# A change to a kernel

A Trainium2 kernel in raw Bass. Each change is traced through the code before it is run; then its result is given, and at the end why.

## The inputs

From the reference program:

~~~python
kernel_name = 'mk_pixart_seq_d4_seqx_r4_77e580'
~~~

The reference program's inputs, by name, type and shape:

~~~text
x: float32 [4, 1024, 256]
cond_1024: float32 [4, 256]
ctx_1024: float32 [4, 77, 256]
mask_BxS2_ik0: int32 [4, 77]
L0_xcond_ln_gamma: float32 [256]
L0_xcond_ln_beta: float32 [256]
L0_xcond_Wq: float32 [256, 256]
L0_xcond_Wk: float32 [256, 256]
L0_xcond_Wv: float32 [256, 256]
L0_xcond_router_W: float32 [768, 3]
L0_xcond_router_b: float32 [3]
L0_xcond_e_w1: float32 [3, 768, 512]
L0_xcond_e_b1: float32 [3, 512]
L0_xcond_e_w2: float32 [3, 512, 256]
L0_xcond_e_b2: float32 [3, 256]
L0_xcond_gate_w1: float32 [768, 256]
L0_xcond_gate_b1: float32 [256]
L0_xcond_gate_w2: float32 [256, 256]
L0_xcond_gate_b2: float32 [256]
L0_xcond_out_w: float32 [256, 256]
L0_xcond_out_b: float32 [256]
L1_xcond_ln1_g: float32 [256]
L1_xcond_ln1_b: float32 [256]
L1_xcond_ln3_g: float32 [256]
L1_xcond_ln3_b: float32 [256]
L1_xcond_ln2_g: float32 [256]
L1_xcond_ln2_b: float32 [256]
L1_xcond_sa_wq: float32 [256, 256]
L1_xcond_sa_bq: float32 [256]
L1_xcond_sa_wk: float32 [256, 256]
L1_xcond_sa_bk: float32 [256]
L1_xcond_sa_wv: float32 [256, 256]
L1_xcond_sa_bv: float32 [256]
L1_xcond_sa_wo: float32 [256, 256]
L1_xcond_sa_bo: float32 [256]
L1_xcond_ca_wq: float32 [256, 256]
L1_xcond_ca_bq: float32 [256]
L1_xcond_ca_wk: float32 [256, 256]
L1_xcond_ca_bk: float32 [256]
L1_xcond_ca_wv: float32 [256, 256]
L1_xcond_ca_bv: float32 [256]
L1_xcond_ca_wo: float32 [256, 256]
L1_xcond_ca_bo: float32 [256]
L1_xcond_tp_w: float32 [256, 768]
L1_xcond_tp_b: float32 [768]
L1_xcond_w1: float32 [256, 1024]
L1_xcond_b1: float32 [1024]
L1_xcond_w2: float32 [1024, 256]
L1_xcond_b2: float32 [256]
L2_xcond_adaln_w: float32 [256, 1536]
L2_xcond_adaln_b: float32 [1536]
L2_xcond_qkv_w: float32 [256, 768]
L2_xcond_qkv_b: float32 [768]
L2_xcond_sa_proj_w: float32 [256, 256]
L2_xcond_sa_proj_b: float32 [256]
L2_xcond_q_w: float32 [256, 256]
L2_xcond_q_b: float32 [256]
L2_xcond_kv_w: float32 [256, 512]
L2_xcond_kv_b: float32 [512]
L2_xcond_ca_proj_w: float32 [256, 256]
L2_xcond_ca_proj_b: float32 [256]
L2_xcond_fc1_w: float32 [256, 1024]
L2_xcond_fc1_b: float32 [1024]
L2_xcond_fc2_w: float32 [1024, 256]
L2_xcond_fc2_b: float32 [256]
L3_xcond_Wq: float32 [256, 256]
L3_xcond_bq: float32 [256]
L3_xcond_Wkv: float32 [256, 512]
L3_xcond_bkv: float32 [512]
L3_xcond_Wp: float32 [256, 256]
L3_xcond_bp: float32 [256]
L3_xcond_Wss_q: float32 [256, 512]
L3_xcond_bss_q: float32 [512]
L3_xcond_Wss_kv: float32 [256, 512]
L3_xcond_bss_kv: float32 [512]
~~~

## The kernel

This version passes the check below. Parts that the changes do not touch are left out, as marked.

~~~python
from contextlib import ExitStack
import concourse.bass as bass
from concourse import mybir
F32 = mybir.dt.float32
F32R = mybir.dt.float32r
I32 = mybir.dt.int32
ACT = mybir.ActivationFunctionType
ALU = mybir.AluOpType
AX = mybir.AxisListType
P = 128
B, N, D, S = 4, 1024, 256, 77
KC = D // P
NT = N // P
HALF = 512
NH = N // HALF
TPH = HALF // P
HEADS, HD = 16, 16
GH = 4
GROUPS = HEADS // GH
SP_ = S + 1
E, RH = 3, 512
SW = SP_ + E
RM = E * RH // P
GM = D // P
FF = 4 * D
FM = FF // P
STACK = 64
MAXROW = 32
MASKROW = 33
PAIRS = HEADS // 2
NSEL = 2 * 2 * (PAIRS // KC)
SEL = {"q": 0, "k": NSEL // 2}
MASKED = -1.0e30
SCALE = HD ** -0.5
COLS = [("L0_ln_gamma", 2), ("L0_ln_beta", 2), ("L0_e_b1", RM), ("L0_gate_b1", GM),
# ... lines 36 to 39 left out
COL, NCOL = {}, 0
# ... lines 41 to 43 left out
ROWS = ["out_b", "gate_b2", "sa_bo", "tp_b0", "tp_b1", "tp_b2", "ca_bo", "b2", "sa_proj_b", "g_sa", "g_ff",
        "ca_proj_b", "fc2_b", "bp", "router_b"]
ROW = {n: i for i, n in enumerate(ROWS)}
NROW = len(ROWS)
class Marks:
    def __init__(self, known=None):
        self.known, self.count, self.at, self.bank = known, {}, {}, {}
        self.start, self.now = {}, None
    def add(self, sem, step=None, by=1):
        self.count[sem.name] = self.count.get(sem.name, 0) + by
        if step is not None:
            assert (sem.name, self.now, step) not in self.at, step
            self.at[sem.name, self.now, step] = self.count[sem.name]
        return by
    def passes(self, loop):
        for it in range(B):
            self.now = (loop, it)
            for name, n in self.count.items():
                self.start.setdefault((loop, it, name), n)
            yield it
        self.now = None
    def upto(self, loop, it, sem, steps):
        if self.known is None:
            return it + 1
        k = self.known
        if not steps:
            return k.start[loop, it, sem.name]
        return max(k.at[sem.name, (loop, it) if (sem.name, (loop, it), step) in k.at else None, step] for step in steps)
    def put(self, step, bank):
        self.bank[self.now, step] = bank
    def where(self, step):
        return 0 if self.known is None else self.known.bank[self.now, step]
MODULES = [("L1sa", "self"), ("L1ca", "cross"), ("L1mlp", "mlp"), ("L2sa", "self"), ("L2ca", "cross"), ("L2mlp", "mlp"),
           ("L3ca", "cross")]
KIND = dict(MODULES)
def pass_schedule():
    steps = []
    def put(tag, *which):
        steps.extend((tag,) + w for w in which)
    def projections(which, n):
        return [("P", which, c, n) for c in range(KC)]
    def self_lead(tag):
        first = tag == "L1sa"
        put(tag, ("T", 0), *[("load",)] * first, ("P", "q", 0, 0), ("P", "k", 0, 0), ("N", 1), ("T", 1), ("P", "q", 1, 0),
            ("K", "dddd", "q", 0, 0), ("K", "aaaa", "k", 0, 0), ("P", "k", 0, 1), ("P", "q", 0, 1), ("V", 0), ("K", "ddaa", "k", 0, 1), *[("mask",)] * first)
    def self_attention(tag, follow):
        maxima, turn = [], []
        for g in range(GROUPS):
            for n in range(NH):
                scores = [("A", g, n, t, j) for t in range(TPH) for j in range(GH)]
                behind = 1 if (g, n) == (0, 1) else 4
                maxima += turn[:1] + scores[:behind] + turn[1:] + scores[behind:]
                turn = [("both", g, n), ("M", g, n)]
        maxima += turn
        def halves(which, c, n, who="a"):
            return [("K", 2 * who + "--", which, c, n), ("K", "--" + 2 * who, which, c, n)]
        beside = ([("P", "k", 1, 0)] + halves("q", 0, 1) + [("P", "q", 1, 1)] + halves("k", 1, 0) + [("P", "k", 1, 1)]
                  + [w for k in halves("q", 1, 0, "A") + halves("q", 1, 1, "A") for w in (k, None)] + halves("k", 1, 1, "A"))
        taken = 0
        def more(upto):
            nonlocal taken
            while taken < len(maxima) and (maxima[taken][0] != "A" or sum(m[0] == "A" for m in maxima[:taken]) < upto):
                put(tag, maxima[taken])
                taken += 1
        first_slot = GH * TPH
        for i in range(first_slot):
            more(i + 1)
            put(tag, *[w for w in beside[i:i + 1] if w])
        more(first_slot + 1)
        put(tag, *beside[first_slot:], ("add",))
        lead = first_slot + 4
        more(lead)
        lag = 2
        units = [(g, n, kt) for g in range(GROUPS) for n in range(NH) for kt in range(NT)]
        end = len(units)
        turn, waiting = None, []
        for u in range(end + lag):
            upto = lead + min(3 * (u + 1), 2 * (u + 1) + 4)
            if u < end:
                put(tag, *[("S",) + units[u] + (j,) for j in range(2)])
            if u < 3:
                put(tag, ("V", u + 1))
            if u >= lag:
                waiting.append(units[u - lag])
            busy = taken < len(maxima)
            held = turn is not None and busy
            halves_of = waiting[0] if waiting and len(waiting) == 1 and not held and busy and waiting[0][2] else None
            if turn is not None and not held:
                put(tag, ("OT",) + turn)
            if halves_of:
                put(tag, ("PVh",) + halves_of)
            elif waiting and not held:
                put(tag, ("PV",) + waiting.pop(0))
            if u < end:
                if busy:
                    more(upto - 1)
                put(tag, *[("S",) + units[u] + (j,) for j in range(2, GH)])
            if held:
                put(tag, ("OT",) + turn)
            elif waiting:
                put(tag, ("PV",) + waiting.pop(0))
            turn = units[u - lag][:2] if u >= lag and units[u - lag][2] == NT - 1 else None
            if turn is not None:
                assert not waiting
                put(tag, ("O",) + turn)
            if u < end:
                more(upto)
            if u == end - 6:
                put(tag, *[("aT", 0, c) for c in range(KC)])
            elif u in (end - 5, end - 4):
                put(tag, ("o", u - end + 5))
            elif u == end - 3:
                put(follow, ("N", 0))
    def cross_lead(tag, before):
        first, then = projections("q", 0)
        if before:
            put(tag, ("T", 0))
            put(before, ("OT", GROUPS - 1, NH - 1))
            put(tag, ("zero",), *projections("k", 0))
            put(before, *[("aT", NH - 1, c) for c in range(KC)])
            put(tag, ("K", "dddd", "k", 0, 0), first)
            put(before, ("o", 2))
            put(tag, ("K", "aaaa", "k", 1, 0))
            put(before, ("o", 3))
            put(tag, ("N", 1), ("K", "aaaa", "q", 0, 0), then)
        else:
            put(tag, ("T", 0), *projections("k", 0), ("N", 1), first, then, ("T", 1), ("K", "dddd", "k", 0, 0), ("K", "aaaa", "q", 0, 0),
                ("P", "q", 0, 1))
    def cross_attention(tag, follow, before):
        maxima = [("A", i // TPH, n, i % TPH, 0) for n in range(NH) for i in range(GROUPS * TPH)]
        def singles(which, c, n):
            return [("K", "-" * i + "A" + "-" * (PAIRS // KC - 1 - i), which, c, n) for i in range(PAIRS // KC)]
        if before:
            put(tag, *maxima[:4], ("T", 1), *maxima[4:8], ("K", "AAAA", "q", 1, 0), ("P", "q", 0, 1), *maxima[8:10], ("V", 0), ("P", "q", 1, 1))
        else:
            put(tag, *maxima[:2], ("K", "adad", "k", 1, 0), *maxima[2:4], ("K", "AAAA", "q", 1, 0), *maxima[4:6], ("P", "q", 1, 1), *maxima[6:10], ("V", 0))
        put(tag, *maxima[10:14], ("K", "aaaa", "q", 0, 1), *maxima[14:16])
        put(tag, ("add",), ("M", 0, 0))
        for i, k in enumerate(singles("q", 1, 1)):
            put(tag, *maxima[16 + 2 * i:18 + 2 * i], k)
        last = maxima[24:] + [("M", 0, 1)]
        units = [(g, n, 0) for n in range(NH) for g in range(GROUPS)]
        if follow:
            put(follow, ("split", "W1"), ("split", "W2"))
        lag = 2
        for u in range(len(units) + lag):
# ... lines 190 to 193 left out
            if u >= lag:
                put(tag, ("PV",) + units[u - lag], ("O",) + units[u - lag][:2])
            if u < len(units):
                put(tag, ("S",) + units[u] + (2,), *last[4 * u + 2:4 * u + 4])
            if u == GROUPS + lag + 1:
                put(tag, *[("aT", 0, c) for c in range(KC)])
            elif u == GROUPS + lag + 2:
                put(tag, ("o", 0))
        put(tag, ("OT", GROUPS - 1, NH - 1), ("o", 1), *[("aT", NH - 1, c) for c in range(KC)])
        if not follow:
            put(tag, ("out", 0), ("out", 1), ("o", 2), ("o", 3), ("out", 2), ("out", 3))
# ... lines 205 to 208 left out
    def mlp(tag, follow):
        put(follow, *[("context",)] * (follow == "L3ca"))
        put(tag, ("add",), ("up", 1, 0), ("up", 1, 1), *[("up", 1, m) for m in range(2, 5)])
        put(tag, *[("up", 1, m) for m in range(5, FM)], ("o", 0))
        put(follow, *[("cT",)] * (follow == "L3ca"))
        put(tag, ("o", 1))
        put(follow, ("N", 0))
        put(tag, ("o", 2), ("o", 3))
    put(MODULES[0][0], ("begin", 0), ("begin", 1), ("N", 0))
    for i, (tag, kind) in enumerate(MODULES):
        follow = MODULES[i + 1][0] if i + 1 < len(MODULES) else None
        before = MODULES[i - 1][0] if i and MODULES[i - 1][1] == "self" else None
        if kind == "mlp":
            mlp(tag, follow)
# ... lines 223 to 229 left out
PASS = pass_schedule()
HALVED = {k for k in PASS if k[1] == "PVh"}
EXPERT_ORDER = [("H", 0, 0), ("H", 0, 1), ("O", 0, 0), ("H", 0, 2), ("O", 0, 1), ("H", 0, E), ("O", 0, 2), ("H", 1, 0), ("G", 0, 0),
                ("H", 1, 1), ("O", 1, 0), ("H", 1, E), ("O", 1, 1), ("H", 1, 2), ("K", 1, 0), ("G", 1, 0), ("O", 1, 2)]
def stacked(e, lo, hi):
    return slice(STACK * e + lo, STACK * e + hi)
def stack_pairs(who, which, c, n):
    return [(pp, c * (PAIRS // KC) + pp, ("K", which, c * (PAIRS // KC) + pp, n), {"a": "act", "d": "dve"}[w.lower()])
            for pp, w in enumerate(who) if w != "-"]
def stacks_for(tag, engine, g, n):
    return [(tag,) + stack for k in PASS if k[:2] == (tag, "K") for _, pair, stack, by in stack_pairs(*k[2:])
            if by == engine and pair * 2 // GH == g and (k[3] == "k" or k[5] == n)]
def constant_rows(row):
    import numpy as np
    out = np.zeros((P, 1), np.float32)
    out[[row, STACK + row]] = 1.0
    return out
# ... lines 247 to 259 left out
def build(nc, T, M):
    ctx = ExitStack()
    with ctx:
        at = [16512]
        def place(name, shape, dt=F32, offset=None):
            size = 4
            for d in shape[1:]:
                size *= d
            size = -(-size // 32) * 32
            if offset is None:
                offset = at[0]
                at[0] += size
            return nc.alloc_sbuf_tensor_at(name, shape, dt, offset=offset)
        def sem(name):
            return ctx.enter_context(nc.semaphore(name))
# ... lines 275 to 368 left out
        small = place("small", [P, 128])
# ... lines 370 to 396 left out
        ps = ctx.enter_context(nc.psum_tensor("ps", [P, 8, HALF], F32))
        def w256(i, k, n=D):
            return slot[i][:, 512 * k:512 * k + KC * n].rearrange("p (c n) -> p c n", c=KC)
# ... lines 400 to 411 left out
        def col(name, c):
            return cols[:, COL[name] + c:COL[name] + c + 1]
        ATT = {
# ... lines 415 to 423 left out
        SLOT_OF = {"L1sa": slot_loaded[0], "L1ca": slot_loaded[1], "L2sa": slot_loaded[0], "L2ca": slot_loaded[1],
                   "L3ca": slot_loaded[2]}
        SLOT_OF.update(L1mlp=slot_loaded[2], L2mlp=slot_loaded[2])
        LAST_LOAD = {tag: tag if KIND[tag] == "mlp" else (tag, 3) for tag in KIND}
        LN_OF = {"L1sa": "ln1", "L1ca": "ln3", "L1mlp": "ln2", "L2sa": "ln4", "L2ca": "ln5", "L2mlp": "ln6", "L3ca": "ln7"}
        EPS = {"ln1": 1e-5, "ln3": 1e-5, "ln2": 1e-5, "ln4": 1e-6, "ln5": 1e-6, "ln6": 1e-6, "ln7": 1e-5}
        NEXT_LN = {tag: LN_OF[follow] for (tag, _), (follow, _) in zip(MODULES, MODULES[1:])}
        GATED = ("L2sa", "L2mlp")
        ROW_OF = {"L1sa": 0, "L1ca": 1, "L1mlp": 2, "L2sa": 4, "L2ca": 5, "L2mlp": 1, "L3ca": 2}
        GATE_OF = {"L2sa": 3, "L2mlp": 0}
        LOAD_OF = {tag: "second" if tag in ("L2mlp", "L3ca") else "first" for tag in ROW_OF}
        MODULATED = ((("tp", 0, ("tp_b0", "sa_bo")), ("tp", 1, ("tp_b1", "ca_bo"))), (("tp", 2, ("tp_b2", "b2")), ("ada", 2, ("g_sa",))),
                     (("ada", 5, ("g_ff",)),), ((None, 0, ("sa_proj_b",)), (None, 0, ("fc2_b",))))
        ROWS_AT = {"sa_bo": 0, "ca_bo": 1, "b2": 2, "g_sa": 3, "sa_proj_b": 4, "g_ff": 5, "fc2_b": 6}
        LOADED = 16
        def wide(src):
            return src.rearrange("(c p) n -> p c n", p=P)
        UNITS = {tag: [k for k in PASS if k[:2] == (tag, "PV")] for tag in ATT}
        def buffer_of(name):
            tag, _, g, n, kt = name[:5]
            return UNITS[tag].index((tag, "PV", g, n, kt)) % 4
        def whole_of(name):
            same_half = [k for k in PASS if k[:2] == name[:2] and k[4] == name[4]]
            i = same_half.index(name)
            return 2 * name[4] + i % 2, same_half[i - 2] if i >= 2 else None
        def maxima_of(tag, g, n):
            return (n, HEADS, GH * g, ("M", 0, n)) if KIND[tag] == "cross" else ((NH * g + n) % 2, GH, 0, ("M", g, n))
        @block.sync
        def _(sp):
# ... lines 453 to 471 left out
            sp.wait_ge(dve_done, M.upto("experts", 0, dve_done, ("mods",)))
            sp.dma_start(T["rows_of"].rearrange("b o (r d) -> b (o r) d", d=D), staged_rows).then_inc(modulation_stored, LOADED)
            sp.dma_start(T["mods_of"].rearrange("b p m -> p b m"), staged_mods).then_inc(modulation_stored, LOADED)
            sp.wait_ge(modulation_stored, 2 * LOADED)
            sp.wait_ge(x_stored, (1 + 4) * LOADED)
            sp.wait_ge(dve_done, M.upto("experts", B - 1, dve_done, (("ln0", "xh", NT - 1),)))
            sp.dma_start(xin[:], T["x0"][0].rearrange("(t p) d -> p t d", p=P)).then_inc(x_loaded, M.add(x_loaded, None, LOADED))
            sp.wait_ge(mm_done, M.upto("blocks", 0, mm_done, ()))
# ... lines 480 to 482 left out
            for it in M.passes("blocks"):
                def upto(sem, *steps):
                    return M.upto("blocks", it, sem, steps)
# ... lines 486 to 498 left out
                def stack_maxima(tag):
                    for g, n in [(g, n) for g in range(GROUPS) for n in range(NH)] if KIND[tag] == "self" else [(0, 0), (0, 1)]:
# ... lines 501 to 507 left out
                        else:
                            for j in range(GH):
                                sp.dma_start(qs[stacked(j % 2, MAXROW, MAXROW + 1), 2 * g + j // 2, n * HALF:(n + 1) * HALF].bitcast(F32),
                                             mrow[TPH * j:TPH * (j + 1), z * HALF:z * HALF + P]
                                             ).then_inc(maxima_stacked[g][n], M.add(maxima_stacked[g][n], (tag, j - GH + 2), LOADED))
                stack_maxima("L1sa")
                sp.wait_ge(pool_done, upto(pool_done, ("row", "L1sa")))
# ... lines 515 to 543 left out
        def _(pe):
            owner = {}
            ring = [0]
            def mm(out, lhsT, rhs, start=True, stop=True):
                return pe.matmul(out, lhsT, rhs, start=start, stop=stop)
            def take(step, act=None, dve=None, banks=None):
                if banks is None:
                    banks = (ring[0] % 8,)
                    ring[0] += 1
                was = [owner[b] for b in banks if b in owner]
                for b in banks:
                    owner[b] = ("act", act) if act else ("dve", dve)
                M.put(step, banks[0])
                return banks[0], [s for e, s in was if e == "act"], [s for e, s in was if e == "dve"]
            def pick(name, n=P):
                r = ROW[name]
                return ident[0:NROW, r:r + 1].to_broadcast([NROW, n]), rows[:]
            def turn(upto, tag, halves=range(NH)):
                for n in halves:
                    for c in range(KC):
                        b, act_was, dve_was = take((tag, "T", n, c), act=(tag, "hT", n, c))
                        pe.wait_ge(act_done, upto(act_done, *act_was))
                        for i in range(TPH):
                            t = TPH * n + i
                            pe.wait_ge(dve_done, upto(dve_done, (tag, "xh", t), *dve_was))
                            ins = pe.transpose(ps[:, b, i * P:(i + 1) * P], tok[:, t, c * P:(c + 1) * P], ident[:])
                        ins.then_inc(mm_done, M.add(mm_done, (tag, "T", n, c)))
# ... lines 571 to 573 left out
            def before(sem, *steps):
                return M.upto("experts", 0, sem, steps) if steps else 1
            def keys_of(upto, tag, conditions):
                b, act_was, dve_was = take((tag, "kv"), act=(tag, "kv"))
                pe.wait_ge(act_done, upto(act_done, *act_was))
                pe.wait_ge(dve_done, upto(dve_done, *dve_was))
                pe.wait_ge(conditions_loaded, upto(conditions_loaded, conditions))
                pe.wait_ge(experts_loaded["kv"], 2 * LOADED)
                for i, w in enumerate((wk0, wv0)):
                    for c in range(KC):
                        o = (i * KC + c) * SP_
                        for k in range(KC):
                            ins = mm(ps[:, b, o:o + SP_], w[:, k, c * P:(c + 1) * P], ctxT[:, k, :], k == 0, k == KC - 1)
                ins.then_inc(mm_done, M.add(mm_done, (tag, "kv")))
            def queries_of(upto, tag):
                b, act_was, dve_was = take((tag, "a"), act=(tag, "a"))
                pe.wait_ge(act_done, upto(act_done, (tag, "kv"), *act_was))
                pe.wait_ge(dve_done, upto(dve_done, *dve_was))
                pe.wait_ge(experts_loaded["q"], LOADED)
                for c in range(KC):
                    for k in range(KC):
                        ins = mm(ps[:, b, c * SP_:(c + 1) * SP_], wqT[:, k, c * P:(c + 1) * P], kv0T[:, k, :], k == 0, k == KC - 1)
                ins.then_inc(mm_done, M.add(mm_done, (tag, "a")))
# ... lines 597 to 641 left out
            for it in M.passes("experts"):
                def upto(sem, *steps):
                    return M.upto("experts", it, sem, steps)
# ... lines 645 to 690 left out
                def evidence(n, m, b):
                    mm(ps[:, b, :], u0[0:S, m * P:(m + 1) * P], wT[0:S, n * HALF:(n + 1) * HALF], False, True
                       ).then_inc(mm_done, M.add(mm_done, ("L0", "h", n, m)))
# ... lines 694 to 707 left out
                def gate_output(n):
                    for i2 in range(2):
                        t2 = 2 * n + i2
                        b, act_was, dve_was = take(("L0", "g", t2), dve=("L0", "gb", t2))
                        pe.wait_ge(act_done, upto(act_done, *(("L0", "h", n, RM + c) for c in range(KC)), *act_was))
                        pe.wait_ge(dve_done, upto(dve_done, *dve_was))
                        pe.wait_ge(experts_loaded["out"], LOADED)
                        for i in range(2):
                            tt = slice((2 * i2 + i) * P, (2 * i2 + i + 1) * P)
                            for k in range(KC):
                                ins = mm(ps[:, b, i * D:(i + 1) * D], hidg[:, k, tt], gw2[:, k, :], k == 0, k == KC - 1)
                        ins.then_inc(mm_done, M.add(mm_done, ("L0", "g", t2)))
# ... lines 720 to 735 left out
                for kind, n, e in EXPERT_ORDER:
# ... lines 737 to 743 left out
                    else:
                        keys_of(upto, "next", "experts")
                        queries_of(upto, "next")
                turn(upto, "ln0")
            TAIL = {("OT", (GROUPS - 1, NH - 1)): 0, ("aT", (NH - 1, 0)): 1, ("aT", (NH - 1, 1)): 0, ("o", (2,)): 1, ("o", (3,)): 0}
            USED = [0] * 7
            for it in M.passes("blocks"):
                owner.clear()
                rings = {"small": 0, "single": 0, "wide": 0}
                used = [0] * 7
                asked = {t: 0 for t in KIND}
                def upto(sem, *steps):
                    return M.upto("blocks", it, sem, steps)
                weights_used, entered = set(), set()
                for name in PASS:
# ... lines 759 to 764 left out
                    alone = KIND[tag] != "self"
                    if not alone and tag not in entered:
                        entered.add(tag)
                        used[:] = USED
                    def shared(kind):
                        count = 2 if kind == "A" else 1
                        if TPH * GH <= asked[tag] < GROUPS * NH * TPH * GH:
                            among = (0, 2) if count == 2 else (4, 5, 6)
                        else:
                            count = 2 if kind == "A" else 1
                            among = range(8 - count)
                        asked[tag] += kind == "A"
                        b = min(among, key=lambda i: max(used[i:i + count]))
                        used[b:b + count] = [max(used) + (1 if count == 1 else 3)] * count
                        return tuple(range(b, b + count))
                    def small():
                        if not alone and (kind, step[1:]) in TAIL:
                            b = 6 + TAIL[kind, step[1:]] % 2
                            return b, (b,)
                        if not alone:
                            banks = shared(kind)
                            return banks[0], banks
                        rings["small"] += 1
                        many = kind == "A" or KIND[tag] == "mlp" and kind == "o"
                        b = (0, 1, 6, 7)[rings["small"] % 4] if many else rings["small"] % 2
                        return b, (b,)
                    def single():
                        if not alone:
                            return shared(kind)
                        rings["single"] += 1
                        return (2 + rings["single"] % 4,)
                    if kind in ("P", "V") and tag not in weights_used:
                        weights_used.add(tag)
                        pe.wait_ge(SLOT_OF[tag], upto(SLOT_OF[tag], LAST_LOAD[tag]))
                    if kind in ("begin", "load", "mask", "N", "add", "O", "both", "zero", "context", "out", "split"):
                        continue
                    if kind == "T":
                        n = step[1]
                        for c in range(KC):
                            b, banks = small()
                            _, act_was, dve_was = take((ln, "T", n, c), act=(ln, "hT", n, c), banks=banks)
                            pe.wait_ge(act_done, upto(act_done, *act_was))
# ... lines 807 to 812 left out
                    if kind == "cT":
                        b, banks = small()
                        _, act_was, dve_was = take(name, act="kvT", banks=banks)
                        pe.wait_ge(act_done, upto(act_done, *act_was))
# ... lines 817 to 819 left out
                    elif kind == "P":
                        which, c, n = step[1:]
                        w, rows_in, kn = (wq, hT, HALF) if which == "q" else (wk, src, SP_ if cross else HALF)
                        b, act_was, dve_was = take(name, act=name, banks=single())
                        needed = [(ln, "hT", n, k) for k in range(KC)] if which == "q" or not cross else ["kvT"] * (tag == "L3ca")
                        pe.wait_ge(act_done, upto(act_done, *needed, *act_was))
                        pe.wait_ge(dve_done, upto(dve_done, *dve_was))
# ... lines 827 to 837 left out
                    elif kind == "K":
                        who, which, c, n = step[1:]
                        hi, lo = (qh, ql) if which == "q" else (kh, kl)
                        kn = SP_ if cross and which == "k" else HALF
                        part = slice(n * HALF, n * HALF + kn)
                        masked = tag == "L1ca" and which == "k"
                        stacks = stack_pairs(who, which, c, n)
                        pe.wait_ge(pool_done, upto(pool_done, (tag, "P", which, c, n)))
                        if masked:
                            pe.wait_ge(dve_done, upto(dve_done, "mrowb"))
                        banks = []
                        for pp, pair, stack, by in stacks:
                            b, act_was, dve_was = take((tag,) + stack, banks=single(), **{by: (tag,) + stack})
                            banks.append(b)
                            pe.wait_ge(act_done, upto(act_done, *act_was))
                            pe.wait_ge(dve_done, upto(dve_done, *dve_was))
                            r = slice(0, P) if who.isupper() else slice(2 * HD * pp, 2 * HD * (pp + 1))
                            mm(ps[:, b, 0:kn], sel[r, SEL[which] + pp, :], hi[r, c, part], True, False)
                        for (pp, pair, stack, by), b in zip(stacks, banks):
                            r = slice(0, P) if who.isupper() else slice(2 * HD * pp, 2 * HD * (pp + 1))
                            if masked:
                                mm(ps[:, b, 0:kn], sel[r, NSEL, :], mrowb[r], False, False)
                            mm(ps[:, b, 0:kn], sel[r, SEL[which] + PAIRS // KC + pp, :], lo[r, c, part], False, True
                               ).then_inc(mm_done, M.add(mm_done, (tag,) + stack))
                        continue
                    elif kind == "A":
                        g, n, t, j = step[1:]
                        a, banks = small()
                        _, act_was, dve_was = take(name, dve=name, banks=banks)
                        pe.wait_ge(act_done, upto(act_done, *stacks_for(tag, "act", g, n), *act_was))
                        pe.wait_ge(dve_done, upto(dve_done, *stacks_for(tag, "dve", g, n), *dve_was))
                        tt = slice((TPH * n + t) * P, (TPH * n + t + 1) * P)
                        if cross:
                            for pair in (2 * g, 2 * g + 1):
                                o = pair % 2 * 2 * SP_
                                ins = mm(ps[:, a, o:o + 2 * SP_], qs[:, pair, tt], kz[:, pair])
                        else:
                            pair, i = 2 * g + j // 2, j % 2
                            for e in range(2):
                                r = stacked(e, 0, STACK)
                                ins = mm(ps[:, a + e, :], qs[r, pair, tt], ks[r, pair, i * HALF:(i + 1) * HALF])
                    elif kind == "M":
                        g, n = step[1:]
                        z, w, _, _ = maxima_of(tag, g, n)
                        a, banks = small()
                        _, act_was, dve_was = take(name, act=name, banks=banks)
                        pe.wait_ge(act_done, upto(act_done, *act_was))
                        last = (tag, "A", GROUPS - 1, n, TPH - 1, 0) if cross else (tag, "both", g, n)
                        pe.wait_ge(dve_done, upto(dve_done, last, *dve_was))
                        if cross:
                            for t in range(TPH):
                                ins = pe.transpose(ps[0:w, a, t * P:(t + 1) * P], mx[:, z, t, 0:w], ident[:])
                        else:
                            ins = pe.transpose(ps[0:TPH * GH, a, 0:P], mx[:, z, 0, :], ident[:])
                    elif kind == "S":
                        g, n, kt, j = step[1:]
                        if (kt, j) == (0, 0) and not (cross and g):
                            pe.wait_ge(maxima_stacked[g][n], upto(maxima_stacked[g][n], (tag, 1)))
                        if cross:
                            b = 2 + 2 * (rings["wide"] % 2)
                            rings["wide"] += 1
                            _, act_was, dve_was = take(name, act=name, banks=(b, b + 1))
                        else:
                            b, act_was, dve_was = take(name, act=name, banks=single())
                        pe.wait_ge(act_done, upto(act_done, *act_was))
                        pe.wait_ge(dve_done, upto(dve_done, *dve_was))
                        h = GH * g + j
                        half = slice(n * HALF, (n + 1) * HALF)
                        if cross:
                            for e in range(2):
                                r = stacked(e, 0, STACK) if n * GROUPS + g >= 2 else slice(0, P)
                                ins = mm(ps[0:kw, b + e, :], kz[r, h // 2, e, 0:kw], qs[r, h // 2, half])
                        else:
                            r = stacked(h % 2, 0, STACK)
                            ins = mm(ps[:, b, :], ks[r, h // 2, kt * P:(kt + 1) * P], qs[r, h // 2, half])
                    elif kind in ("PV", "PVh"):
                        g, n, kt = step[1:]
                        full = (tag, "PV", g, n, kt)
                        u = buffer_of(full)
                        halved = (tag, "PVh", g, n, kt) in HALVED
                        cs = slice(0, HALF) if not halved else slice(0, HALF // 2) if kind == "PVh" else slice(HALF // 2, HALF)
                        b, act_was = 7, []
                        if cross:
                            b, act_was, dve_was = take(name, dve=(tag, "O", g, n), banks=(6 + u % 2,))
                            pe.wait_ge(dve_done, upto(dve_done, *dve_was))
                        elif kt == 0:
                            _, act_was, dve_was = take(name, act=(tag, "O", g, n), banks=(7,))
                            pe.wait_ge(dve_done, upto(dve_done, *dve_was))
                        pe.wait_ge(act_done, upto(act_done, (tag, "S", g, n, kt, GH - (2 if cross else 1)), (tag, "V", 0 if cross else kt // 2), *act_was))
                        for j in range(GH):
                            ins = mm(ps[32 * j:32 * j + 32, b, cs], v[0:kw, kt, GH * g + j, :],
                                     probs[0:kw, u, j, cs], kt == 0, cross or kt == NT - 1 and kind == "PV")
                        if kind == "PVh":
                            continue
                    elif kind == "OT":
                        g, n = step[1:]
                        a, banks = small() if cross or asked[tag] == GROUPS * NH * TPH * GH else (7, (7,))
                        _, act_was, dve_was = take(name, dve=(tag, "tok", g, n), banks=banks)
                        pe.wait_ge(act_done, upto(act_done, *[(tag, "O", g, n)] * (not cross), *act_was))
# ... lines 937 to 940 left out
                    elif kind == "aT":
                        n, c = step[1:]
                        a, banks = small()
                        _, act_was, dve_was = take(name, act=name, banks=banks)
                        pe.wait_ge(act_done, upto(act_done, *act_was))
                        pe.wait_ge(dve_done, upto(dve_done, *((tag, "tok", g, n) for g in range(GROUPS)), *dve_was))
                        for i in range(TPH):
                            ins = pe.transpose(ps[:, a, i * P:(i + 1) * P], tok[:, TPH * n + i, c * P:(c + 1) * P], ident[:])
# ... lines 949 to 958 left out
                    elif kind == "o":
                        t2 = step[1]
                        a, banks = small()
                        _, act_was, dve_was = take(name, dve=(tag, "x", t2), banks=banks)
                        if KIND[tag] == "mlp":
# ... lines 964 to 981 left out
        def _(act):
            def load_tokens(it, step=None):
                act.dma_start(xin[:], T["x"][it].rearrange("(t p) d -> p t d", p=P)).then_inc(xin_loaded, M.add(xin_loaded, step, LOADED))
            def load_conditions(it, loop):
                act.dma_start(ctxT[:], T["ctxT"][it].rearrange("(c p) s -> p c s", p=P)
                              ).then_inc(conditions_loaded, M.add(conditions_loaded, None, LOADED))
                act.dma_start(cond[:], T["condT"][it]).then_inc(conditions_loaded, M.add(conditions_loaded, loop, LOADED))
            def affine(upto, tag, gain, shift, n):
                for c in range(KC):
                    act.wait_ge(mm_done, upto(mm_done, (tag, "T", n, c)))
                    src, dst = ps[:, M.where((tag, "T", n, c)), :], hT[:, c, n * HALF:(n + 1) * HALF]
                    if gain is None:
                        ins = act.activation(dst, src, ACT.Copy)
                    else:
                        ins = act.activation(dst, src, ACT.Identity, bias=shift(c), scale=gain(c))
                    ins.then_inc(act_done, M.add(act_done, (tag, "hT", n, c)))
            def affine_split(upto, tag, gain, shift, n):
                half = slice(n * HALF, (n + 1) * HALF)
                for c in range(KC):
                    act.wait_ge(mm_done, upto(mm_done, (tag, "T", n, c)))
                    act.activation(hTh[:, c, half], ps[:, M.where((tag, "T", n, c)), :], ACT.Identity, bias=shift(c), scale=gain(c))
                for c in range(KC):
                    act.activation(whole[:, KC * n + c, :], ps[:, M.where((tag, "T", n, c)), :], ACT.Identity, bias=shift(c),
                                   scale=gain(c)).then_inc(act_done, M.add(act_done, (tag, "hT", n, c)))
# ... lines 1006 to 1008 left out
            act.wait_ge(constants_loaded, 6 * LOADED)
            act.activation(small[:, 127:128], cols[:, 0:1], ACT.Copy).then_inc(act_done, M.add(act_done))
            act.dma_start(T["x0"][B][0:P, 0:P], ident[:]).then_inc(x_stored, M.add(x_stored, None, LOADED))
            def before(sem, *steps):
                return M.upto("experts", 0, sem, steps) if steps else 1
            def keys_of(upto, tag):
                act.wait_ge(mm_done, upto(mm_done, (tag, "kv")))
                b = M.where((tag, "kv"))
                act.activation(kv0T[:], ps[:, b, 0:2 * KC * SP_].rearrange("p (c s) -> p c s", s=SP_), ACT.Copy
                               ).then_inc(act_done, M.add(act_done, (tag, "kv")))
                act.wait_ge(mm_done, upto(mm_done, (tag, "a")))
                b = M.where((tag, "a"))
                act.activation(a0[:, :, 0:SP_], ps[:, b, 0:KC * SP_].rearrange("p (c s) -> p c s", s=SP_), ACT.Copy, scale=D ** -0.5
                               ).then_inc(act_done, M.add(act_done, (tag, "a")))
            def gates(upto, n):
                for t2 in (2 * n, 2 * n + 1):
                    act.wait_ge(dve_done, upto(dve_done, ("L0", "gb", t2)))
                    act.activation(sg[:, t2 % 2], sg[:, t2 % 2], ACT.Tanh, scale=0.5).then_inc(act_done, M.add(act_done, ("L0", "g", t2)))
            def store(upto, it, n):
                for t2 in (2 * n, 2 * n + 1):
                    act.wait_ge(dve_done, upto(dve_done, ("L0", "x", t2)))
                    act.dma_start(T["x0"][it].rearrange("(t p) d -> p t d", p=P)[:, 2 * t2:2 * t2 + 2, :],
                                  x[:, 2 * t2:2 * t2 + 2, :]).then_inc(x_stored, M.add(x_stored, t2, LOADED))
# ... lines 1032 to 1046 left out
                def upto(sem, *steps):
                    return M.upto("experts", it, sem, steps)
# ... lines 1049 to 1099 left out
            GAIN = {"ln1": lambda c: col("L1_ln1_g", c), "ln3": lambda c: col("L1_ln3_g", c), "ln2": lambda c: col("L1_ln2_g", c),
                    "ln4": lambda c: mod[:, 2 + c:3 + c], "ln5": None, "ln6": lambda c: mod[:, 6 + c:7 + c],
                    "ln7": lambda c: mod3[:, c:c + 1]}
            SHIFT = {"ln1": lambda c: col("L1_ln1_b", c), "ln3": lambda c: col("L1_ln3_b", c), "ln2": lambda c: col("L1_ln2_b", c),
                     "ln4": lambda c: mod[:, c:c + 1], "ln5": None, "ln6": lambda c: mod[:, 4 + c:5 + c],
                     "ln7": lambda c: mod3[:, 2 + c:3 + c]}
            GELU = {"L1mlp": (ACT.Gelu, "L1_b1"), "L2mlp": (ACT.Gelu_apprx_tanh, "L2_fc1_b")}
            for it in M.passes("blocks"):
                def upto(sem, *steps):
                    return M.upto("blocks", it, sem, steps)
                for name in PASS:
# ... lines 1111 to 1193 left out
                    elif kind == "O" and not cross:
                        g, n = step[1:]
                        act.wait_ge(mm_done, upto(mm_done, (tag, "PV", g, n, NT - 1), *[(tag, "OT", g - 1, n)] * (g > 0)))
                        act.activation(ow[:, n * HALF:(n + 1) * HALF], ps[:, 7, :], ACT.Copy).then_inc(act_done, M.add(act_done, name))
                    elif kind == "aT":
# ... lines 1199 to 1218 left out
        def _(dve):
            def stats(upto, tag, t, src):
                dve.bn_stats(st[:, t, :], src[:, t, :]).then_inc(dve_done, M.add(dve_done, (tag, "st", t)))
            def spread(upto, tag, h, eps):
                tt = slice(TPH * h, TPH * h + TPH)
                dve.wait_ge(dve_done, upto(dve_done, (tag, "st", TPH * h + TPH - 1)))
                dve.memset(ve[:, tt], 0.0)
                for t in range(TPH * h, TPH * h + TPH):
                    dve.bn_aggr(mv[:, t, :], st[:, t, :]).then_inc(dve_done, M.add(dve_done, (tag, "ag", t)))
                dve.wait_ge(dve_done, upto(dve_done, (tag, "ag", TPH * h + TPH - 1)))
                dve.tensor_scalar(ve[:, tt], mv[:, tt, 1], eps, None, ALU.add).then_inc(dve_done, M.add(dve_done, (tag, "ve", h)))
            def normalise(upto, tag, h, src):
                dve.wait_ge(pool_done, upto(pool_done, (tag, "rstd", h)))
                for t in range(TPH * h, TPH * h + TPH):
                    dve.tensor_scalar(tok[:, t, :], src[:, t, :], mv[:, t, 0:1], rstd[:, t:t + 1], ALU.subtract, ALU.mult
                                      ).then_inc(dve_done, M.add(dve_done, (tag, "xh", t)))
# ... lines 1235 to 1240 left out
            def before(sem, *steps):
                return M.upto("experts", 0, sem, steps) if steps else 1
# ... lines 1243 to 1288 left out
            for it in M.passes("experts"):
                def upto(sem, *steps):
                    return M.upto("experts", it, sem, steps)
                for n in range(NH):
                    tt = slice(TPH * n, TPH * n + TPH)
                    both = ps[:, M.where(("L0", "s", n)), 0:TPH * SW].rearrange("p (t s) -> p t s", s=SW)
                    dve.wait_ge(mm_done, upto(mm_done, ("L0", "s", n)))
                    dve.tensor_copy(lg[:, tt], both[:, :, SP_:]).then_inc(dve_done, M.add(dve_done, ("L0", "lt0", n)))
                    dve.tensor_reduce(nmx[:, tt], both[:, :, 0:S], AX.X, ALU.max, negate=True).then_inc(dve_done, M.add(dve_done, ("L0", "nmx", n)))
                for n in range(NH):
                    tt = slice(TPH * n, TPH * n + TPH)
# ... lines 1300 to 1326 left out
                def so_far(t):
                    return acc[t % TPH // 2][:, t % 2, :]
                def start(n):
                    if n:
                        dve.wait_ge(dve_done, upto(dve_done, ("L0", "x", 1)))
                    else:
                        dve.wait_ge(dve_done, upto(dve_done, ("L0", "p")))
                    for e in range(E):
                        for t in range(TPH * n, TPH * n + TPH):
                            if e:
                                dve.wait_ge(dve_done, upto(dve_done, ("L0", "base", t, e - 1)))
                            dve.scalar_tensor_tensor(so_far(t), b2o[e][:], lg[:, t, e:e + 1], so_far(t) if e else rrow[:], ALU.mult, ALU.add
                                                     ).then_inc(dve_done, M.add(dve_done, ("L0", "base", t, e)))
                def accumulate(n, e, i2):
                    b = M.where(("L0", "O", n, e, i2))
                    dve.wait_ge(mm_done, upto(mm_done, ("L0", "O", n, e, i2)))
                    for i in range(2):
                        t = TPH * n + 2 * i2 + i
                        dve.wait_ge(dve_done, upto(dve_done, ("L0", "acc", n, e - 1, i2) if e else ("L0", "base", t, E - 1)))
                        ins = dve.scalar_tensor_tensor(so_far(t), ps[:, b, i * D:(i + 1) * D], lg[:, t, e:e + 1], so_far(t), ALU.mult, ALU.add)
                    ins.then_inc(dve_done, M.add(dve_done, ("L0", "acc", n, e, i2)))
                def gates(n):
                    for i2 in range(2):
                        t2 = 2 * n + i2
                        dve.wait_ge(mm_done, upto(mm_done, ("L0", "g", t2)))
                        if n:
                            dve.wait_ge(dve_done, upto(dve_done, ("L0", "x", i2)))
                        dve.tensor_tensor(sg[:, i2], ps[:, M.where(("L0", "g", t2)), :].rearrange("p (i d) -> p i d", i=2),
                                          grow[:].unsqueeze(1).to_broadcast([P, 2, D]), ALU.add).then_inc(dve_done, M.add(dve_done, ("L0", "gb", t2)))
                def finish(n, i2):
                    t2 = 2 * n + i2
                    xx, aa = x[:, 2 * t2:2 * t2 + 2, :], acc[i2][:]
                    dve.wait_ge(act_done, upto(act_done, ("L0", "g", t2)))
                    dve.wait_ge(dve_done, upto(dve_done, ("L0", "acc", n, E - 1, i2)))
                    dve.scalar_tensor_tensor(sg[:, i2], sg[:, i2], 1.0, aa, ALU.add, ALU.mult
                                             ).then_inc(dve_done, M.add(dve_done, ("L0", "sg", t2)))
                    dve.wait_ge(dve_done, upto(dve_done, ("L0", "sg", t2)))
                    if t2 == 0:
                        dve.wait_ge(residual_loaded, upto(residual_loaded, "x"))
                    dve.scalar_tensor_tensor(xx, sg[:, i2], 0.5, xx, ALU.mult, ALU.add
                                             ).then_inc(dve_done, M.add(dve_done, ("L0", "x", t2)))
# ... lines 1368 to 1394 left out
            for it in M.passes("blocks"):
                def upto(sem, *steps):
                    return M.upto("blocks", it, sem, steps)
                turned = []
                for name in PASS:
# ... lines 1400 to 1474 left out
                    elif kind == "both":
                        g, n = step[1:]
                        z = maxima_of(tag, g, n)[0]
                        if NH * g + n >= 2:
                            dve.wait_ge(mm_done, upto(mm_done, (tag, "M", g - 1, n)))
                        dve.wait_ge(dve_done, upto(dve_done, (tag, "A", g, n, TPH - 1, GH - 1)))
                        dve.tensor_tensor(mx[:, z, 0, :].rearrange("p (c e t) -> p t c e", t=TPH, e=2), mxh[:, z, :, :, 0, :], mxh[:, z, :, :, 1, :], ALU.min
                                          ).then_inc(dve_done, M.add(dve_done, (tag, "both", g, n)))
                    elif kind == "O" and cross:
                        g, n = step[1:]
                        dve.wait_ge(mm_done, upto(mm_done, (tag, "PV", g, n, 0), *[(tag, "OT", g - 2, n)] * (g > 1)))
                        dve.tensor_copy(ow[:, g % 2 * HALF:(g % 2 + 1) * HALF], ps[:, M.where((tag, "PV", g, n, 0)), :]
                                        ).then_inc(dve_done, M.add(dve_done, name))
# ... lines 1488 to 1501 left out
        def _(pool):
            def rsqrt(upto, tag, h):
                tt = slice(TPH * h, TPH * h + TPH)
                pool.wait_ge(dve_done, upto(dve_done, (tag, "ve", h)))
                pool.tensor_tensor(rstd[:, tt], ve[:, tt], nhalf[:, tt], ALU.pow).then_inc(pool_done, M.add(pool_done, (tag, "rstd", h)))
            def split_tokens(upto, tag, lo, n):
                half = slice(n * HALF, (n + 1) * HALF)
                for c in range(KC):
                    pool.wait_ge(act_done, upto(act_done, (tag, "hT", n, c)))
                    pool.tensor_tensor(lo[:, c, half], whole[:, KC * n + c, :], hTh[:, c, half].bitcast(F32), ALU.subtract
                                       ).then_inc(pool_done, M.add(pool_done, (tag, "lo", n, c)))
            pool.wait_ge(dve_done, 1)
            def before(sem, *steps):
                return M.upto("experts", 0, sem, steps) if steps else 1
# ... lines 1516 to 1520 left out
                def upto(sem, *steps):
                    return M.upto("experts", it, sem, steps)
# ... lines 1523 to 1533 left out
            for it in M.passes("blocks"):
                def upto(sem, *steps):
                    return M.upto("blocks", it, sem, steps)
                for name in PASS:
# ... lines 1538 to 1546 left out
                    elif kind == "add":
                        if tag == "L1sa":
                            for t2 in range(4):
                                pool.wait_ge(out_stored[t2], upto(out_stored[t2]))
                        pool.wait_ge(dve_done, upto(dve_done, (ln, "xh", NT - 1)))
                        pool.wait_ge(rows_loaded, upto(rows_loaded, LOAD_OF[tag]))
                        pool.tensor_tensor(x[:], xin[:] if tag == "L1sa" else x[:], row[ROW_OF[tag]][:].unsqueeze(1).to_broadcast([P, NT, D]), ALU.add
# ... lines 1554 to 1561 left out
                    elif kind == "split":
                        w, hi, lo, loaded = (W1, W1h, W1l, slot_loaded[2]) if step[1] == "W1" else (W2, W2h, W2l, slot_loaded[3])
                        pool.wait_ge(loaded, upto(loaded, tag))
                        if step[1] == "W1":
                            before = MODULES[[m for m, _ in MODULES].index(tag) - 2][0]
                            pool.wait_ge(mm_done, upto(mm_done, (before, "S", GROUPS - 1, NH - 1, NT - 1, GH - 1)))
                        pool.tensor_tensor(hi[:], w, zero.unsqueeze(2).to_broadcast(w.shape), ALU.add).then_inc(pool_done, M.add(pool_done, name + ("hi",)))
                        pool.wait_ge(pool_done, upto(pool_done, name + ("hi",)))
# ... lines 1570 to 1577 left out
_OUT = (B, N, D)
def kernel(**inputs):
# ... lines 1580 to 1582 left out
    def given(name):
        for full in (name, name.replace("_", "_xcond_", 1)):
            if full in inputs:
                return np.asarray(inputs[full])
        raise KeyError(name)
    def again(a):
        return np.concatenate([a, a[B - 1:B]])
# ... lines 1590 to 1611 left out
    def program(marks):
        nc = bacc.Bacc("TRN2", target_bir_lowering=False, num_devices=1)
        T = {n: nc.dram_tensor(f"in_{n}", a.shape, mybir.dt.from_np(a.dtype), kind="ExternalInput").ap() for n, a in arrays.items()}
        T["x0"] = nc.dram_tensor("x_after_block0", (B + 1, N, D), F32, kind="Internal").ap()
        T["rows_of"] = nc.dram_tensor("rows_of_batches", (B, 1, 7 * D), F32, kind="Internal").ap()
        T["mods_of"] = nc.dram_tensor("modulation_of_batches", (B, P, 16), F32, kind="Internal").ap()
        T["out"] = nc.dram_tensor("out", _OUT, F32, kind="ExternalOutput").ap()
        build(nc, T, marks)
        return nc
# ... lines 1621 to 1626 left out
~~~

## The check

Each version is built for the chip and then run in the instruction-level simulator with its race detector on. The run must end, and the outputs must be finite and agree with the reference within bounds. A version can fail by a data race, a semaphore race, a deadlock, NaN or inf, wrong values, a read of memory that it has not written, or a refusal by the build. The simulator fills memory that was never written with NaN and refuses most reads of bytes that still belong to an earlier tile.

## Change 1, to the kernel above

~~~diff
--- before.py
+++ after.py
@@ -93,7 +93,7 @@
                 scores = [("A", g, n, t, j) for t in range(TPH) for j in range(GH)]
                 behind = 1 if (g, n) == (0, 1) else 4
                 maxima += turn[:1] + scores[:behind] + turn[1:] + scores[behind:]
-                turn = [("both", g, n), ("M", g, n)]
+                turn = [("both", g, n)] + [("M", g, n)] * (g == 0)
         maxima += turn
         def halves(which, c, n, who="a"):
             return [("K", 2 * who + "--", which, c, n), ("K", "--" + 2 * who, which, c, n)]
@@ -118,7 +118,7 @@
         end = len(units)
         turn, waiting = None, []
         for u in range(end + lag):
-            upto = lead + min(3 * (u + 1), 2 * (u + 1) + 4)
+            upto = lead + min(3 * (u + 1), 2 * (u + 1) + 8)
             if u < end:
                 put(tag, *[("S",) + units[u] + (j,) for j in range(2)])
             if u < 3:
@@ -130,7 +130,13 @@
             halves_of = waiting[0] if waiting and len(waiting) == 1 and not held and busy and waiting[0][2] else None
             if turn is not None and not held:
                 put(tag, ("OT",) + turn)
-            if halves_of:
+            rows_of = [m[1:] for m in maxima if m[0] == "both"][2 * u // NT // 2 + 1:][:1] if u % NT == 3 and u > NT else []
+            if rows_of:
+                assert ("both",) + rows_of[0] in maxima[:taken], (u, rows_of)
+                put(tag, ("M",) + rows_of[0])
+            if rows_of:
+                pass
+            elif halves_of:
                 put(tag, ("PVh",) + halves_of)
             elif waiting and not held:
                 put(tag, ("PV",) + waiting.pop(0))
@@ -142,6 +148,9 @@
                 put(tag, ("OT",) + turn)
             elif waiting:
                 put(tag, ("PV",) + waiting.pop(0))
+                if u >= end:
+                    while waiting:
+                        put(tag, ("PV",) + waiting.pop(0))
             turn = units[u - lag][:2] if u >= lag and units[u - lag][2] == NT - 1 else None
             if turn is not None:
                 assert not waiting
@@ -879,7 +888,7 @@
                     elif kind == "M":
                         g, n = step[1:]
                         z, w, _, _ = maxima_of(tag, g, n)
-                        a, banks = small()
+                        a, banks = small() if cross or g == 0 else (7, (7,))
                         _, act_was, dve_was = take(name, act=name, banks=banks)
                         pe.wait_ge(act_done, upto(act_done, *act_was))
                         last = (tag, "A", GROUPS - 1, n, TPH - 1, 0) if cross else (tag, "both", g, n)
~~~

### Trace

1. The diff, hunk by hunk.
 - Hunk 1: `maxima` keeps `("M", g, n)` only for g == 0; `both` stays for all eight (g, n).
 - Hunk 2: the pace of score steps, `upto`, changes from `+ 4` to `+ 8`.
 - Hunk 3: `rows_of` emits M from the unit loop at u % 8 == 3, u > 8, and takes the place of the first PV/PVh of that trip.
 - Hunk 4: at u >= end, the remaining `waiting` units are drained.
 - Hunk 5: on PE, M of g > 0 in self modules writes bank 7 (`(7, (7,))`) instead of `small()`. Semaphores touched: act_done, dve_done and mm_done.

2. Hunks 1 and 3, coverage. NT = 8, end = 64, lag = 2. The index is `2 * u // NT // 2 + 1`. For u = 11: 22//8 = 2, //2 = 1, index 2, which is (1,0). For u = 19, 27, 35, 43, 51 the indices are 3, 4, 5, 6, 7, the last being (3,1). For u = 59 the index is 8 and the slice is empty. So every (g, n) gets exactly one M, and the `Marks.add` assertion against duplicates is not met. The first S of index i is unit 8i, and its M is at u = 8(i-1)+3, so M precedes the S that needs it. Coverage is complete.

3. Does the new assertion hold? lead = 16 + 4 = 20. The `more(upto)` at the end of trip u brings the A count to 20 + min(3(u+1), 2(u+1)+8), and takes any non-A step that follows. Before u = 11 (end of u = 10) this is 20 + 30 = 50, and both(1,0) follows the 48th A. Before u = 19: 66 against 64. Before u = 27: 82 against 80. Before u = 51: 130, so all 128 are taken. The assertion passes at every M.

4. `mx` reuse: `both` waits on `(tag, "M", g - 1, n)` for index >= 2. both(2,0), index 4, follows 80 A's, which is at u = 25; M(1,0) is at u = 11. both(3,1) comes at u = 49, after M(2,1) at u = 35. Each wait points backward on PE, so no cycle arises here.

5. Hunk 5: bank 7 is also where PV accumulates (`b, act_was = 7, []`). Can M land inside an accumulation? First trip of interest:
 - End of u = 9: unit 7 has kt = 7, so `turn` = (0,0) and O is put.
 - u = 10: A's remain (count 48 after u = 9), so busy and held are both true. No first PV; after the S steps, OT goes out and the `elif waiting` is skipped. waiting = [8].
 - u = 11: waiting = [8, 9]; M(1,0) is put and PV skipped; after S 2..3, PV of unit 8 (kt = 0) is put.
 So the order is OT, M, PV kt=0. M's take finds `("dve", tok)` as the owner of 7 from OT, waits on it, and sets the owner to act M; PV kt=0 then waits on M's evacuation. This trip closes cleanly. At u = 12, waiting = [9, 10] and both are popped, so the drain is restored.

6. That order depends on `held`, thus on `busy = taken < len(maxima)`, at u = 8i + 2. The A counts at the end of the preceding trip:
 - u = 18, after 17: 64, busy.
 - u = 26, after 25: 80, busy.
 - u = 34, after 33: 20 + 68 + 8 = 96, busy.
 - u = 42, after 41: 112, busy.
 - u = 50, after 49: 20 + min(150, 108) = 128.
 The total is GROUPS * NH * TPH * GH = 4*2*4*4 = 128. After the 128th A, the loop also takes the trailing both(3,1), as it is not an A. With hunk 1 no M follows it. Hence taken == len(maxima), and busy is False at u = 50. With the old `+ 4` the count there was 124, still busy.

7. Trip u = 50 by hand. `turn` = (2,1), set at u = 49 because unit 47 has kt = 7. held = False. waiting = [48]; unit 48 is (3,0,0). `if turn is not None and not held` puts OT(2,1). rows_of is empty since 50 % 8 = 2. halves_of is None as busy is False. `elif waiting and not held` puts PV(3,0,0). The later `elif waiting` finds nothing.
 Trip u = 51: S 0..1 of unit 51, waiting = [49], then rows_of = (3,1) and M(3,1) is put, followed by S 2..3 and PV(3,0,1).
 So here M follows PV kt=0 and sits before kt = 1..7.

8. What does PE do at that M? At PV(3,0,0), `take(name, act=(tag, "O", g, n), banks=(7,))` sets owner[7] = ("act", (tag,"O",3,0)). Could another take replace that owner before M? The steps between are S of units 50 and 51. asked is 128, so `shared` takes its else branch, `range(8 - count)` = 0..6. OT(2,1) came before PV, and used small(), also 0..6. Owner 7 stands.
 M(3,1) then runs `take(name, act=name, banks=(7,))`, gets act_was = [(tag,"O",3,0)], and executes `pe.wait_ge(act_done, upto(act_done, *act_was))`. In the pass with known marks, this is the act_done count after O(3,0).

9. When does ACT reach that count? The O branch does `act.wait_ge(mm_done, upto(mm_done, (tag, "PV", g, n, NT - 1), ...))`, with (g,n) = (3,0): PV(3,0,7), unit 55, is put at u = 57. That PV sits after M(3,1) in PE's own stream. PE is stopped at the wait in front of M and cannot issue it; ACT cannot pass O(3,0). The O increment is the one that brings act_done to the awaited value, and ACT's stream follows PASS order. PE waits on ACT and ACT on PE: a closed cycle, on every schedule, first met in L1sa of batch 0.

10. Would the wrong data show instead? M would overwrite partitions 0..15, columns 0..127 of bank 7, and a transpose there disturbs has_written bits, as the Trainium skill's PSUM page says of a clear over bank × quadrant. The wait stands before the transpose, so that write is never issued.

11. Hunk 4: after the last maxima no unit is held, so waiting holds at most one unit at u = 64 and 65; the drain adds nothing. `assert not waiting` at u = 9, 17, ... 65 holds, as waiting is emptied at u = 12 and similar trips. The build of the schedule therefore completes. stack_maxima and ACT's M evacuation are partly left out; the cycle does not need them.

12. Weighing: no assertion fires, and the earlier M steps at u = 11 to 43 are ordered by their waits. M(3,1) at u = 51 comes inside the (3,0) accumulation because `+ 8` ends the scores one trip too early, and its wait names a copy that depends on later PE work. The forecast is a hang.

Verdict before the run: it deadlocks (chance of passing: 4 in 100).

### Result

The version deadlocked.

~~~text
DeadlockException: Deadlock detected!
simulate(): machine quiescent with 13 timeline(s) still parked — deadlock:
  Core 0: PE waits for ACT, ACT waits for PE.
  Core 0: PE is stuck at I-5807 (EventSemaphore, just before kernel.py:900): act_done (Sem101) is 472 and must be >= 500. ACT I-31608 (Activation, kernel.py:1186) would add 1, but comes 1 instruction after I-31607, where ACT is stuck; 3086 more instructions would add to it.
  Core 0: ACT is stuck at I-31607 (EventSemaphore, just before kernel.py:1186): mm_done (Sem100) is 705 and must be >= 706. PE I-5808 (Matmult, kernel.py:900) would add 1, but comes 1 instruction after I-5807, where PE is stuck; 5219 more instructions would add to it.
  Core 0: PL
~~~

## Trying a fix

Steps 6 to 9 found it, except that ACT likely parks at M(3,1)'s own evacuation, since line 900's transpose supplies mm_done 706. PE's 500 is 472 plus that copy, 26 score steps and O(3,0). `busy` must last through trip 50. The message is cut at `PL`.

~~~diff
--- before.py
+++ after.py
@@ -119,5 +119,5 @@
         turn, waiting = None, []
         for u in range(end + lag):
-            upto = lead + min(3 * (u + 1), 2 * (u + 1) + 8)
+            upto = lead + min(3 * (u + 1), 2 * (u + 1) + 6)
             if u < end:
                 put(tag, *[("S",) + units[u] + (j,) for j in range(2)])
~~~

With `+ 6`, 126 scores precede trip 50, so `held` delays PV(3,0,0) until after M(3,1). Trip 50 ends at 128 with `both` taken, so the assertion holds. At every M trip 8k + 3 the count is 16k + 32, exactly what its `both` needs, with no slack. OT(2,1) sees 127 scores and stays in bank 7, as at earlier turns. The remaining risk is a later fault in left-out evacuation lines. Chance of passing: 86 in 100.

The patched version passed the check.

The run confirms that with `+ 6` M(3,1) no longer closes the cycle; the patched version was not run on a chip. The patch cures the fault and keeps half of the rise from `+ 4` to `+ 8`. "`busy` must last through trip 50" holds for this repair alone: `held` could be set otherwise. The count to 500 guesses at left-out ACT lines, one increment per score step.

## Why change 1 failed

A bank's recorded owner must be released by work that waits, through any queue, for neither the taker nor a step behind the taker in its queue. The rule comes from the code: PE and ACT each follow `PASS` in order. Before the change, M's `small()` gave self modules one of banks 0 to 6, which kept M out of the PV accumulation in bank 7. The waits are in the program, so a chip would hang too (not run).

The trace in hindsight. The forecast was right, and steps 6 to 8 decided it. Step 9 names O(3,0) as what ACT cannot pass. The message puts ACT's park before that, at an activation that waits for the transpose of M itself; the same cycle closes.

The result settles that the schedule assertions did not stop the build. Step 10's overwrite of bank 7 never ran. In the patched version M(3,1) still writes bank 7, but before PV(3,0,0) opens its accumulation there. Step 11 left ACT's evacuation of M unread, as those lines are left out.

To carry over. When a step is moved onto a bank that also holds an open accumulation, check on every trip, and especially the one where the pacing runs out, that the bank's recorded owner is evacuated by work that depends neither on the moved step nor on later steps of the same queue.
